# Deeper prefetch in the two attention phases: earlier activation loads, four split buffers, and scratch buffers shared to pay for them

A Trainium2 kernel in raw Bass, reviewed for correctness before it was run.

## The reference

~~~python
import numpy as np
import jax
import jax.numpy as jnp
def _softmax(x, axis=-1):
    return jax.nn.softmax(x, axis=axis)
def _gelu(x):
    return jax.nn.gelu(x, approximate=True)
def _silu(x):
    return jax.nn.silu(x)
def _sigmoid(x):
    return jax.nn.sigmoid(x)
def _layernorm(x, axis=-1, eps=1e-05):
    m = jnp.mean(x, axis=axis, keepdims=True)
    v = jnp.var(x, axis=axis, keepdims=True)
    return (x - m) / jnp.sqrt(v + eps)
def _scatter_add(tgt, idx, src, axis=0):
    return tgt.at[idx].add(src)
def _segment_sum(src, seg, n):
    return jax.ops.segment_sum(src, seg, n)
kernel_name = 'mk_recurrent_d2_jaxref_r8_2af2d1'
def setup_inputs(seed: int=0):
    np.random.seed(seed)
    _w = jnp.asarray
    def _L0_attn_setup():
        import jax, jax.numpy as jnp
        import numpy as np
        HEADS = 16
        def _binarize(W):
            alpha = jnp.mean(jnp.abs(W), axis=tuple(range(1, W.ndim)), keepdims=True)
            B = W + jax.lax.stop_gradient(jnp.sign(W) - W)
            return alpha * B
        def _binlinear(x, W, b):
            Wb = _binarize(W)
            return jnp.einsum('btc,oc->bto', x, Wb) + b
        key = jax.random.key(seed)
        ks = jax.random.split(key, 9)
        dim = 128
        B, T = (4, 256)
        inp = {'x': jax.random.normal(ks[0], (B, T, dim), jnp.float32), 'Wq': jax.random.normal(ks[1], (dim, dim), jnp.float32) * 0.02, 'bq': jax.random.normal(ks[2], (dim,), jnp.float32) * 0.02, 'Wk': jax.random.normal(ks[3], (dim, dim), jnp.float32) * 0.02, 'bk': jax.random.normal(ks[4], (dim,), jnp.float32) * 0.02, 'Wv': jax.random.normal(ks[5], (dim, dim), jnp.float32) * 0.02, 'bv': jax.random.normal(ks[6], (dim,), jnp.float32) * 0.02, 'Wp': jax.random.normal(ks[7], (dim, dim), jnp.float32) * 0.02, 'bp': jax.random.normal(ks[8], (dim,), jnp.float32) * 0.02}
        return inp
    _L0_attn_in = _L0_attn_setup()
    def _L0_ffn_setup():
        import jax, jax.numpy as jnp
        import numpy as np
        B, S, H = (4, 256, 128)
        D = 256
        E = 8
        K = 2
        key = jax.random.key(seed)
        ks = jax.random.split(key, 8)
        w = lambda k, shape: jax.random.normal(k, shape, jnp.float32) * 0.02
        return {'hidden_states': jax.random.normal(ks[0], (B, S, H), jnp.float32), 'gate_w': w(ks[1], (H, E)), 'w_gate': w(ks[2], (E, H, D)), 'w_up': w(ks[3], (E, H, D)), 'w_down': w(ks[4], (E, D, H)), 'ws_gate': w(ks[5], (H, D)), 'ws_up': w(ks[6], (H, D)), 'ws_down': w(ks[7], (D, H))}
    _L0_ffn_in = _L0_ffn_setup()
    def _L1_attn_setup():
        import jax, jax.numpy as jnp
        import numpy as np
        import math
        B, L, D_MODEL = (2, 256, 128)
        NUM_HEADS = 16
        FEATURE_DIM = 16
        HEAD_DIM = D_MODEL // NUM_HEADS
        EPS = 1e-12
        def taylor_exp(x):
            d = x.shape[-1]
            r2 = math.sqrt(2.0)
            rd = math.sqrt(d)
            rrd = math.sqrt(rd)
            x2 = (x[..., :, None] * x[..., None, :]).reshape(*x.shape[:-1], d * d) / r2
            ones = jnp.ones_like(x[..., :1])
            return jnp.concatenate([ones, x / rrd, x2 / rd], axis=-1)
        key = jax.random.key(seed)
        k0, k1, k2, k3, k4 = jax.random.split(key, 5)
        hidden_states = jax.random.normal(k0, (B, L, D_MODEL), dtype=jnp.float32)
        s = 1.0 / math.sqrt(D_MODEL)
        Wq = jax.random.normal(k1, (FEATURE_DIM * NUM_HEADS, D_MODEL), dtype=jnp.float32) * s
        Wk = jax.random.normal(k2, (FEATURE_DIM * NUM_HEADS, D_MODEL), dtype=jnp.float32) * s
        Wv = jax.random.normal(k3, (NUM_HEADS * HEAD_DIM, D_MODEL), dtype=jnp.float32) * s
        Wo = jax.random.normal(k4, (D_MODEL, NUM_HEADS * HEAD_DIM), dtype=jnp.float32) * s
        return {'hidden_states': hidden_states, 'Wq': Wq, 'Wk': Wk, 'Wv': Wv, 'Wo': Wo}
    _L1_attn_in = _L1_attn_setup()
    def _L1_ffn_setup():
        import jax, jax.numpy as jnp
        import numpy as np
        B, S, DIM = (4, 512, 128)
        BASE_COUPLING = 0.1
        NUM_CYCLES = 3
        def _gelu(x):
            return jax.nn.gelu(x, approximate=False)
        def _coupling_net(h, w1, b1, w2, b2, w3, b3, w4, b4):
            h = _gelu(h @ w1 + b1)
            h = _gelu(h @ w2 + b2)
            h = _gelu(h @ w3 + b3)
            return jax.nn.sigmoid(h @ w4 + b4)
        def _global_net(h, w1, b1, w2, b2, w3, b3):
            h = _gelu(h @ w1 + b1)
            h = _gelu(h @ w2 + b2)
            return jax.nn.sigmoid(h @ w3 + b3)
        def _twist(x):
            o_r, o_i, p_r, p_i = jnp.split(x, 4, axis=-1)
            return jnp.concatenate([p_r, -p_i, -o_r, o_i], axis=-1)
        key = jax.random.key(seed)
        ks = jax.random.split(key, 9)
        d = DIM
        def w(k, fan_in, fan_out):
            return jax.random.normal(k, (fan_in, fan_out), dtype=jnp.float32) / np.sqrt(fan_in).astype(np.float32)
        inp = {'x': jax.random.normal(ks[0], (B, S, d), dtype=jnp.float32)}
        cn_dims = [(d, d), (d, d // 2), (d // 2, d // 4), (d // 4, 1)]
        for i, (a, b) in enumerate(cn_dims):
            inp[f'cn_w{i + 1}'] = w(ks[1 + i], a, b)
            inp[f'cn_b{i + 1}'] = jnp.zeros((b,), dtype=jnp.float32)
        gc_dims = [(d, d // 2), (d // 2, d // 4), (d // 4, 1)]
        for i, (a, b) in enumerate(gc_dims):
            inp[f'gc_w{i + 1}'] = w(ks[5 + i], a, b)
            inp[f'gc_b{i + 1}'] = jnp.zeros((b,), dtype=jnp.float32)
        inp['adaptive_range'] = jnp.full((1,), 0.2, dtype=jnp.float32)
        return inp
    _L1_ffn_in = _L1_ffn_setup()
    _d = {'L0_attn_x': _L0_attn_in['x'], 'L0_attn_Wq': _L0_attn_in['Wq'], 'L0_attn_bq': _L0_attn_in['bq'], 'L0_attn_Wk': _L0_attn_in['Wk'], 'L0_attn_bk': _L0_attn_in['bk'], 'L0_attn_Wv': _L0_attn_in['Wv'], 'L0_attn_bv': _L0_attn_in['bv'], 'L0_attn_Wp': _L0_attn_in['Wp'], 'L0_attn_bp': _L0_attn_in['bp'], 'L0_ffn_gate_w': _L0_ffn_in['gate_w'], 'L0_ffn_w_gate': _L0_ffn_in['w_gate'], 'L0_ffn_w_up': _L0_ffn_in['w_up'], 'L0_ffn_w_down': _L0_ffn_in['w_down'], 'L0_ffn_ws_gate': _L0_ffn_in['ws_gate'], 'L0_ffn_ws_up': _L0_ffn_in['ws_up'], 'L0_ffn_ws_down': _L0_ffn_in['ws_down'], 'L1_attn_Wq': _L1_attn_in['Wq'], 'L1_attn_Wk': _L1_attn_in['Wk'], 'L1_attn_Wv': _L1_attn_in['Wv'], 'L1_attn_Wo': _L1_attn_in['Wo'], 'L1_ffn_cn_w1': _L1_ffn_in['cn_w1'], 'L1_ffn_cn_b1': _L1_ffn_in['cn_b1'], 'L1_ffn_cn_w2': _L1_ffn_in['cn_w2'], 'L1_ffn_cn_b2': _L1_ffn_in['cn_b2'], 'L1_ffn_cn_w3': _L1_ffn_in['cn_w3'], 'L1_ffn_cn_b3': _L1_ffn_in['cn_b3'], 'L1_ffn_cn_w4': _L1_ffn_in['cn_w4'], 'L1_ffn_cn_b4': _L1_ffn_in['cn_b4'], 'L1_ffn_gc_w1': _L1_ffn_in['gc_w1'], 'L1_ffn_gc_b1': _L1_ffn_in['gc_b1'], 'L1_ffn_gc_w2': _L1_ffn_in['gc_w2'], 'L1_ffn_gc_b2': _L1_ffn_in['gc_b2'], 'L1_ffn_gc_w3': _L1_ffn_in['gc_w3'], 'L1_ffn_gc_b3': _L1_ffn_in['gc_b3'], 'L1_ffn_adaptive_range': _L1_ffn_in['adaptive_range']}
    _x0 = _d['L0_attn_x']
    _d['L0_attn_x'] = jax.random.normal(jax.random.fold_in(jax.random.key(seed), 1), (8, 512, 128), dtype=_x0.dtype)
    del _x0
    return _d
def reference(L0_attn_x, L0_attn_Wq, L0_attn_bq, L0_attn_Wk, L0_attn_bk, L0_attn_Wv, L0_attn_bv, L0_attn_Wp, L0_attn_bp, L0_ffn_gate_w, L0_ffn_w_gate, L0_ffn_w_up, L0_ffn_w_down, L0_ffn_ws_gate, L0_ffn_ws_up, L0_ffn_ws_down, L1_attn_Wq, L1_attn_Wk, L1_attn_Wv, L1_attn_Wo, L1_ffn_cn_w1, L1_ffn_cn_b1, L1_ffn_cn_w2, L1_ffn_cn_b2, L1_ffn_cn_w3, L1_ffn_cn_b3, L1_ffn_cn_w4, L1_ffn_cn_b4, L1_ffn_gc_w1, L1_ffn_gc_b1, L1_ffn_gc_w2, L1_ffn_gc_b2, L1_ffn_gc_w3, L1_ffn_gc_b3, L1_ffn_adaptive_range):
    def _L0_attn_ref(x, Wq, bq, Wk, bk, Wv, bv, Wp, bp):
        import jax, jax.numpy as jnp
        import numpy as np
        HEADS = 16
        def _binarize(W):
            alpha = jnp.mean(jnp.abs(W), axis=tuple(range(1, W.ndim)), keepdims=True)
            B = W + jax.lax.stop_gradient(jnp.sign(W) - W)
            return alpha * B
        def _binlinear(x, W, b):
            Wb = _binarize(W)
            return jnp.einsum('btc,oc->bto', x, Wb) + b
        B, T, C = x.shape
        H = HEADS
        Dh = C // H
        scale = Dh ** (-0.5)
        def split_heads(t):
            return t.reshape(B, T, H, Dh).transpose(0, 2, 1, 3)
        q = split_heads(_binlinear(x, Wq, bq))
        k = split_heads(_binlinear(x, Wk, bk))
        v = split_heads(_binlinear(x, Wv, bv))
        att = jnp.einsum('bhtd,bhsd->bhts', q, k) * scale
        att = jax.nn.softmax(att, axis=-1)
        y = jnp.einsum('bhts,bhsd->bhtd', att, v)
        y = y.transpose(0, 2, 1, 3).reshape(B, T, C)
        return _binlinear(y, Wp, bp)
    def _L0_ffn_ref(hidden_states, gate_w, w_gate, w_up, w_down, ws_gate, ws_up, ws_down):
        import jax, jax.numpy as jnp
        import numpy as np
        B, S, H = (4, 256, 128)
        D = 256
        E = 8
        K = 2
        b, s, h = hidden_states.shape
        x = hidden_states.reshape(-1, h)
        scores = jax.nn.softmax(x @ gate_w, axis=-1)
        topk_w, topk_idx = jax.lax.top_k(scores, K)
        topk_w = topk_w / (jnp.sum(topk_w, axis=-1, keepdims=True) + 1e-20)
        onehot = jax.nn.one_hot(topk_idx, E, dtype=x.dtype)
        w_per_expert = jnp.einsum('nke,nk->ne', onehot, topk_w)
        y = jnp.zeros_like(x)
        for e in range(E):
            hid = jax.nn.silu(x @ w_gate[e]) * (x @ w_up[e])
            y = y + w_per_expert[:, e:e + 1] * (hid @ w_down[e])
        shared = jax.nn.silu(x @ ws_gate) * (x @ ws_up) @ ws_down
        return (y + shared).reshape(b, s, h)
    def _L1_attn_ref(hidden_states, Wq, Wk, Wv, Wo):
        import jax, jax.numpy as jnp
        import numpy as np
        import math
        B, L, D_MODEL = (2, 256, 128)
        NUM_HEADS = 16
        FEATURE_DIM = 16
        HEAD_DIM = D_MODEL // NUM_HEADS
        EPS = 1e-12
        def taylor_exp(x):
            d = x.shape[-1]
            r2 = math.sqrt(2.0)
            rd = math.sqrt(d)
            rrd = math.sqrt(rd)
            x2 = (x[..., :, None] * x[..., None, :]).reshape(*x.shape[:-1], d * d) / r2
            ones = jnp.ones_like(x[..., :1])
            return jnp.concatenate([ones, x / rrd, x2 / rd], axis=-1)
        b, l, _ = hidden_states.shape
        q = (hidden_states @ Wq.T).reshape(b, l, NUM_HEADS, FEATURE_DIM).transpose(0, 2, 1, 3)
        k = (hidden_states @ Wk.T).reshape(b, l, NUM_HEADS, FEATURE_DIM).transpose(0, 2, 1, 3)
        v = (hidden_states @ Wv.T).reshape(b, l, NUM_HEADS, HEAD_DIM).transpose(0, 2, 1, 3)
        qf = taylor_exp(q)
        kf = taylor_exp(k)
        A = jnp.einsum('bhnd,bhmd->bhnm', qf, kf)
        A = jnp.tril(A)
        y = jnp.einsum('bhnm,bhme->bhne', A, v)
        z = 1.0 / (jnp.einsum('bhld,bhld->bhl', qf, jnp.cumsum(kf, axis=2)) + EPS)
        y = y * z[..., None]
        y = y.transpose(0, 2, 1, 3).reshape(b, l, NUM_HEADS * HEAD_DIM)
        return y @ Wo.T
    def _L1_ffn_ref(x, cn_w1, cn_b1, cn_w2, cn_b2, cn_w3, cn_b3, cn_w4, cn_b4, gc_w1, gc_b1, gc_w2, gc_b2, gc_w3, gc_b3, adaptive_range):
        import jax, jax.numpy as jnp
        import numpy as np
        B, S, DIM = (4, 512, 128)
        BASE_COUPLING = 0.1
        NUM_CYCLES = 3
        def _gelu(x):
            return jax.nn.gelu(x, approximate=False)
        def _coupling_net(h, w1, b1, w2, b2, w3, b3, w4, b4):
            h = _gelu(h @ w1 + b1)
            h = _gelu(h @ w2 + b2)
            h = _gelu(h @ w3 + b3)
            return jax.nn.sigmoid(h @ w4 + b4)
        def _global_net(h, w1, b1, w2, b2, w3, b3):
            h = _gelu(h @ w1 + b1)
            h = _gelu(h @ w2 + b2)
            return jax.nn.sigmoid(h @ w3 + b3)
        def _twist(x):
            o_r, o_i, p_r, p_i = jnp.split(x, 4, axis=-1)
            return jnp.concatenate([p_r, -p_i, -o_r, o_i], axis=-1)
        global_context = x.mean(axis=1, keepdims=True)
        gf = _global_net(global_context, gc_w1, gc_b1, gc_w2, gc_b2, gc_w3, gc_b3)
        out = x
        for _ in range(NUM_CYCLES):
            tf = _coupling_net(out, cn_w1, cn_b1, cn_w2, cn_b2, cn_w3, cn_b3, cn_w4, cn_b4)
            combined = 0.7 * gf + 0.3 * tf
            coupling = BASE_COUPLING + adaptive_range * (combined - 0.5) * 2.0
            out = out + coupling * _twist(out)
        return out
    x = L0_attn_x
    xn = _layernorm(x, axis=-1)
    s = _L0_attn_ref(xn, L0_attn_Wq, L0_attn_bq, L0_attn_Wk, L0_attn_bk, L0_attn_Wv, L0_attn_bv, L0_attn_Wp, L0_attn_bp)
    g = _silu(_L0_ffn_ref(xn, L0_ffn_gate_w, L0_ffn_w_gate, L0_ffn_w_up, L0_ffn_w_down, L0_ffn_ws_gate, L0_ffn_ws_up, L0_ffn_ws_down))
    x = x + s * g
    xn = _layernorm(x, axis=-1)
    s = _L1_attn_ref(xn, L1_attn_Wq, L1_attn_Wk, L1_attn_Wv, L1_attn_Wo)
    g = _silu(_L1_ffn_ref(xn, L1_ffn_cn_w1, L1_ffn_cn_b1, L1_ffn_cn_w2, L1_ffn_cn_b2, L1_ffn_cn_w3, L1_ffn_cn_b3, L1_ffn_cn_w4, L1_ffn_cn_b4, L1_ffn_gc_w1, L1_ffn_gc_b1, L1_ffn_gc_w2, L1_ffn_gc_b2, L1_ffn_gc_w3, L1_ffn_gc_b3, L1_ffn_adaptive_range))
    x = x + s * g
    return x
_drawn_inputs = setup_inputs
def setup_inputs(seed=0):
    import zlib
    import numpy as np
    out = dict(_drawn_inputs(seed))
    spreads = {'L1_ffn_cn_b1': (0.0, 2.0),
     'L1_ffn_cn_b2': (0.0, 2.0),
     'L1_ffn_cn_b3': (0.0, 2.0),
     'L1_ffn_gc_b1': (0.0, 2.0),
     'L1_ffn_gc_b2': (0.0, 2.0)}
    factors = {'L0_attn_Wq': 8.0,
     'L0_attn_bq': 8.0,
     'L0_attn_Wk': 8.0,
     'L0_attn_bk': 200.0,
     'L0_attn_Wv': 8.0,
     'L0_attn_bv': 8.0,
     'L0_attn_Wp': 8.0,
     'L0_attn_bp': 8.0,
     'L0_ffn_gate_w': 8.0,
     'L0_ffn_w_gate': 8.0,
     'L0_ffn_w_up': 8.0,
     'L0_ffn_w_down': 8.0,
     'L0_ffn_ws_gate': 8.0,
     'L0_ffn_ws_up': 8.0,
     'L0_ffn_ws_down': 8.0,
     'L1_ffn_cn_w1': 200.0,
     'L1_ffn_cn_w2': 200.0,
     'L1_ffn_cn_w3': 200.0,
     'L1_ffn_cn_w4': 200.0,
     'L1_ffn_gc_w1': 8.0,
     'L1_ffn_gc_w2': 8.0,
     'L1_ffn_gc_w3': 8.0,
     'L1_attn_Wq': 3.086,
     'L1_attn_Wk': 3.023}
    for name, (base, spread) in spreads.items():
        noise = np.random.default_rng([zlib.crc32(name.encode()), seed]).standard_normal(out[name].shape)
        drawn = base * np.exp(spread * noise) if base else spread * noise
        out[name] = jnp.asarray(drawn.astype(out[name].dtype))
    for name, factor in factors.items():
        out[name] = (out[name] * factor).astype(out[name].dtype)
    return out
~~~

## The kernel before

This version passed the check below.

Parts that the change does not touch are left out, as marked.

~~~python
from contextlib import ExitStack
import numpy as np
import concourse.bass as bass
from concourse import mybir
F32 = mybir.dt.float32
BF16 = mybir.dt.bfloat16
U32 = mybir.dt.uint32
ALU = mybir.AluOpType
ACT = mybir.ActivationFunctionType
AX_X = mybir.AxisListType.X
P = 128
C = 128
B, T = 8, 512
TT = T // P
NT = B * TT
H, DH = 16, 8
DQ1 = 16
GH = 4
NG = H // GH
STRIP = P // GH
NCOMP = C + H
STEPS = NG * TT
PAIRS = ((0, 0), (0, 1), (1, 0), (1, 1), (0, 2), (2, 0))
KROWS = 96
EPS_LN = 1e-5
EXPERTS, DFF = 8, 256
CHUNKS = DFF // P
# ... lines 28 to 52 left out
CONST_COLS = 3 * P + NG * NCOMP + P + EXPERTS * EXPERTS
def build_program(nc, io):
    with ExitStack() as whole:
        def keep(name, shape, dt=F32):
            return whole.enter_context(nc.sbuf_tensor(name, shape, dt))
        S = {}
        S["bank"] = [whole.enter_context(nc.psum_tensor(f"bank{i}", [P, T], F32)) for i in range(2)]
        S["quad"] = whole.enter_context(nc.psum_tensor("quad", [P, 4, T], F32))
        S["av"] = whole.enter_context(nc.psum_tensor("av", [P, T], F32))
        S["misc"] = whole.enter_context(nc.psum_tensor("misc", [P, T], F32))
# ... lines 63 to 86 left out
def prepare_weights(nc, io, S):
    names = ("Wq", "Wk", "Wv", "Wp")
    with ExitStack() as ctx:
        def sb(name, shape, dt=F32):
            return ctx.enter_context(nc.sbuf_tensor(name, shape, dt))
        def sem(name):
            return ctx.enter_context(nc.semaphore(name))
# ... lines 94 to 113 left out
        def _(sp):
            sp.dma_start(S["const"][:, :], io["shape_constants"]).then_inc(loaded, 16)
            for n, name in enumerate(names):
# ... lines 117 to 119 left out
                for f in range(2):
# ... lines 121 to 123 left out
                    sp.dma_start(S["bqk"][rows, n:n + 1],
                                 io["L0_attn_bq" if n == 0 else "L0_attn_bk"][rows].rearrange("(h d o) -> d h o", d=DH, o=1),
                                 allow_slow_non_contiguous=True)\
                      .then_inc(small, 16)
            sp.dma_start(S["bv"][:, :], io["L0_attn_bv"].rearrange("(o c) -> o c", o=1).broadcast_to([P, C])).then_inc(small, 16)
            sp.dma_start(S["bp"][:, :], io["L0_attn_bp"].rearrange("(o c) -> o c", o=1).broadcast_to([P, C])).then_inc(small, 16)
            for n, name in enumerate(("Wq", "Wk")):
                for k in range(2):
                    src = io["L1_attn_" + name][k * P:(k + 1) * P, :].rearrange("(h d) c -> d h c", d=DQ1)
                    sp.dma_start(w1[:, 2 * n + k, :], src).then_inc(loaded1, 16)
            for n, name in enumerate(("Wv", "Wo")):
# ... lines 135 to 137 left out
        def _(act):
# ... lines 139 to 143 left out
            act.wait_ge(turned, 2)
            act.activation(S["wT"][:, :], S["misc"][:, :], ACT.Copy).then_inc(copied, 1)
        @block.vector
        def _(dve):
# ... lines 148 to 169 left out
def layer_norm(nc, io, S, tag, source):
    x, xnT = S["x"], S["xnT"]
    with ExitStack() as ctx:
        def sb(name, shape, dt=F32):
            return ctx.enter_context(nc.sbuf_tensor(f"{tag}_{name}", shape, dt))
        def sem(name):
            return ctx.enter_context(nc.semaphore(f"{tag}_{name}"))
# ... lines 177 to 250 left out
def attention0(nc, io, S):
    scale = DH ** -0.5
    with ExitStack() as ctx:
        def sb(name, shape, dt=F32):
            return ctx.enter_context(nc.sbuf_tensor("a0_" + name, shape, dt))
        def sem(name):
            return ctx.enter_context(nc.semaphore("a0_" + name))
        xs = [sb(f"xs{i}", [C, T]) for i in range(2)]
        full = [sb(f"full{i}", [P, T]) for i in range(2)]
        rest = [sb(f"rest{i}", [P, T]) for i in range(2)]
        parts = [sb(f"parts{i}", [P, 3, T], BF16) for i in range(2)]
        qs = [sb(f"qs{i}", [P, H, T], BF16) for i in range(2)]
        ks = [sb(f"ks{i}", [P, H, T], BF16) for i in range(2)]
# ... lines 264 to 269 left out
        rden = sb("rden", [P, 2, H])
        yn = sb("yn", [P, TT, C])
        yT = sb("yT", [C, T])
        so = sb("so", [P, TT, C])
        cleared = sem("cleared")
# ... lines 275 to 280 left out
        split = sem("split")
        stack_a, stack_b = sem("stack_a"), sem("stack_b")
        v_read = sem("v_read")
        max_mm, max_red = sem("max_mm"), sem("max_red")
# ... lines 285 to 293 left out
        bank, quad, av, misc = S["bank"], S["quad"], S["av"], S["misc"]
        wT = S["wT"]
        block = ctx.enter_context(nc.Block())
        STACK = 16 * 2 * len(PAIRS)
        @block.sync
        def _(sp):
            def known(value):
                return value if isinstance(value, int) else sp.snap(sp.to_reg(value))
            def load_xs(b, par, col):
                col = known(col)
                mine, used = known(16 * b), known(b - 1)
                wait(sp, xs_in, mine)
                wait(sp, v_mm, used)
                sp.dma_start(xs[par][:, :], S["xnT"][:, bass.ds(col, T)]).then_inc(xs_in, 16)
            def stack(b, par, half):
                done = stack_b if half else stack_a
                split_now, scores_now, before = known(2 * b + 2), known(64 * (b - 2) + 32 * (half + 1)), known(STACK * b)
                wait(sp, done, before)
                wait(sp, split, split_now)
                wait(sp, s_mm, scores_now)
                rows = slice(64 * half, 64 * half + 64)
                heads = slice(8 * half, 8 * half + 8)
                for n, (i, j) in enumerate(PAIRS):
                    for op, (dst, part) in enumerate(((qs, i), (ks, j))):
                        src = parts[op][rows, part, :]
                        sp.dma_start(dst[par][DH * n:DH * (n + 1), heads, :], src).then_inc(done, 16)
            def max_rows(b, par, half):
                split_now, before = known(2 * b + half + 1), known(48 * (2 * b + half))
                wait(sp, mrows, before)
                wait(sp, ns_done, split_now)
                for i in range(3):
                    sp.dma_start(qs[par][KROWS + i:KROWS + i + 1, 8 * half:8 * half + 8, :],
                                 nparts[:, i, :]).then_inc(mrows, 16)
            def store_s(b, tile0):
                tile0, summed, before = known(tile0), known(b + 1), known(16 * b)
                wait(sp, so_out, before)
                wait(sp, so_done, summed)
                sp.dma_start(S["s"][:, bass.ds(tile0, TT), :], so[:, :, :]).then_inc(so_out, 16)
            def main(i, par, n):
                max_rows(i, par, 1)
                if n <= 5:
                    load_xs(i + 2, par, (i + 2) * T)
                if n >= 1:
                    store_s(i - 1, (i - 1) * TT)
                if n <= 5:
                    stack(i + 2, par, 0)
                if n <= 6:
                    max_rows(i + 1, 1 - par, 0)
                if n <= 5:
                    stack(i + 2, par, 1)
            sp.wait_ge(cleared, 3)
            sp.wait_ge(onesset, 1)
            load_xs(0, 0, 0)
            load_xs(1, 1, T)
            for b in range(2):
                stack(b, b, 0)
                stack(b, b, 1)
            max_rows(0, 0, 0)
            main(0, 0, 0)
            main(1, 1, 1)
            with sp.Fori(1, 3) as j:
                main(j * 2, 0, 2)
                main(j * 2 + 1, 1, 3)
            main(6, 0, 6)
# ... lines 358 to 361 left out
        def _(pool):
            pool.memset(qs[0][:, :, :].bitcast(U32), 0).then_inc(cleared, 1)
            pool.memset(ks[0][:, :, :].bitcast(U32), 0).then_inc(cleared, 1)
            pool.memset(qs[1][:, :, :].bitcast(U32), 0).then_inc(cleared, 1)
            def split_one(b, op):
                f, r, pt = full[op], rest[op], parts[op]
                wait(pool, qk_read, 2 * b + op + 1)
                pool.tensor_tensor(r[:, :], f[:, :], pt[:, 0, :], ALU.subtract).then_inc(rested, 1)
                pool.tensor_tensor(pt[:, 1, :], f[:, :], pt[:, 0, :], ALU.subtract).then_inc(second, 1)
                wait(pool, rested, 2 * b + op + 1)
                wait(pool, second, 2 * b + op + 1)
                pool.tensor_tensor(pt[:, 2, :], r[:, :], pt[:, 1, :], ALU.subtract).then_inc(split, 1)
            for b in range(2):
                for op in range(2):
                    split_one(b, op)
            for i in range(2):
                for op in range(2):
                    split_one(i + 2, op)
            with pool.Fori(1, 3) as j:
                for n in range(2):
                    for op in range(2):
                        split_one(j * 2 + n + 2, op)
        @block.tensor
        def _(pe):
            def q_k(b, par, op):
                if op == 0:
                    wait(pe, xs_in, 16 * (b + 1))
                pe.matmul(misc[:, :], wT[:, op * C:(op + 1) * C], xs[par][:, :], start=True, stop=True)\
                  .then_inc(k_mm if op else q_mm, 1)
            def values(b, par):
                for t in range(TT):
                    last = pe.matmul(misc[:, t * P:(t + 1) * P], xs[par][:, t * P:(t + 1) * P], wT[:, 2 * C:3 * C],
                                     start=True, stop=True)
                last.then_inc(v_mm, 1)
            def max_tile(b, par, u):
                h, qt = u // TT, u % TT
                if u == 0:
                    wait(pe, stack_a, STACK * (b + 1))
                if u == 32:
                    wait(pe, stack_b, STACK * (b + 1))
                if u % 2 == 0:
                    wait(pe, max_red, 32 * b + u // 2 - 1)
# ... lines 404 to 440 left out
            def turn_y(b):
                wait(pe, yn_done, 2 * b + 2)
                for t in range(TT):
                    last = pe.transpose(misc[:, t * P:(t + 1) * P], yn[:, t, :], S["ident"])
                last.then_inc(yt_mm, 1)
            def project(b):
                wait(pe, yt_read, b + 1)
                for t in range(TT):
                    last = pe.matmul(misc[:, t * P:(t + 1) * P], yT[:, t * P:(t + 1) * P], wT[:, 3 * C:4 * C],
                                     start=True, stop=True)
                last.then_inc(pr_mm, 1)
            def finish_step(i, par, k, n):
# ... lines 453 to 457 left out
                elif k == 2:
                    turn_y(i)
                else:
                    project(i)
            def main(i, par, n):
                for t in range(STEPS):
# ... lines 464 to 481 left out
                    if t == 4 and n <= 6:
                        wait(pe, qk_read, 2 * i + 6) if n <= 5 else wait(pe, ns_done, 2 * i + 2)
                        values(i + 1, 1 - par)
                    if 5 <= t <= 8 and n >= 1:
                        if t == 5:
                            wait(pe, v_read, i + 2) if n <= 6 else wait(pe, ns_done, 2 * i + 2)
                        finish_step(i - 1, 1 - par, t - 5, n)
                    if t == 9 and n <= 6:
                        wait(pe, so_done, i) if n >= 1 else wait(pe, v_read, i + 2)
                        max_turn(i + 1, 0)
            q_k(0, 0, 0)
# ... lines 493 to 498 left out
            pe.wait_ge(qk_read, 4)
            values(0, 0)
            for u in range(4 * STEPS):
                max_tile(0, 0, u)
# ... lines 503 to 505 left out
            main(1, 1, 1)
            with pe.Fori(1, 3) as j:
                main(j * 2, 0, 2)
                main(j * 2 + 1, 1, 3)
# ... lines 510 to 516 left out
        def _(act):
            def read_qk(b, op):
                wait(act, k_mm if op else q_mm, b + 1)
                wait(act, stack_b, STACK * b)
                wait(act, split, 2 * b - 1 + op)
                act.activation(full[op][:, :], misc[:, :], ACT.Identity, bias=S["bqk"][:, op:op + 1])
                act.activation(parts[op][:, 0, :], misc[:, :], ACT.Identity, bias=S["bqk"][:, op:op + 1])\
                   .then_inc(qk_read, 1)
            def exps(b, t):
# ... lines 526 to 535 left out
            def read_yT(b):
                wait(act, yt_mm, b + 1)
                wait(act, pr_mm, b)
                act.activation(yT[:, :], misc[:, :], ACT.Copy).then_inc(yt_read, 1)
            def main(i, par, n):
                for t in range(STEPS):
# ... lines 542 to 556 left out
            main(1, 1, 1)
            with act.Fori(1, 3) as j:
                main(j * 2, 0, 2)
                main(j * 2 + 1, 1, 3)
# ... lines 561 to 645 left out
def route(nc, io, S):
    E = EXPERTS
    with ExitStack() as ctx:
        def sb(name, shape, dt=F32):
            return ctx.enter_context(nc.sbuf_tensor("r_" + name, shape, dt))
        def sem(name):
            return ctx.enter_context(nc.semaphore("r_" + name))
# ... lines 653 to 721 left out
def moe(nc, io, S):
    E = EXPERTS
    UNITS = CHUNKS * (E + 1)
    with ExitStack() as ctx:
        def sb(name, shape, dt=F32):
            return ctx.enter_context(nc.sbuf_tensor("m_" + name, shape, dt))
        def sem(name):
            return ctx.enter_context(nc.semaphore("m_" + name))
# ... lines 730 to 755 left out
        def _(sp):
# ... lines 757 to 772 left out
            def store(b, par):
                tile0, before, done = known(b * TT), known(16 * b), known(b + 1)
                wait(sp, x_out, before)
                wait(sp, x_done, done)
                sp.dma_start(S["x"][:, bass.ds(tile0, TT), :], xo[par][:, :, :]).then_inc(x_out, 16)
            load(0, 0)
# ... lines 779 to 792 left out
        def _(pe):
# ... lines 794 to 831 left out
            sequence(1, 1)
            with pe.Fori(1, B // 2) as j:
                for par in range(2):
                    sequence(j * 2 + par, par)
        @block.scalar
        def _(act):
# ... lines 838 to 846 left out
            sequence(1, 1)
            with act.Fori(1, B // 2) as j:
                for par in range(2):
                    sequence(j * 2 + par, par)
        @block.vector
        def _(dve):
            def weigh(b, par, e):
                wait(dve, wb_mm, 8 * b + e + 1)
                wait(dve, u_mm, UNITS * b + 2 * e if e >= 2 else UNITS * b - 2 + 2 * e - 0)
                dve.tensor_tensor(xw[e % 2][:, :], wb_bank[:, :], xs[par][:, :], ALU.mult).then_inc(xw_done, 1)
            def finish(b, par):
                wait(dve, out_silu, b + 1)
                dve.tensor_tensor(prod[:, :, :], gated[:, :, :], st[par][:, :, :], ALU.mult).then_inc(prod_done, 1)
                wait(dve, prod_done, b + 1)
                wait(dve, x_out, 16 * (b - 1))
                dve.tensor_tensor(xo[par][:, :, :], prod[:, :, :], xt[par][:, :, :], ALU.add).then_inc(x_done, 1)
            def sequence(b, par):
                wait(dve, inputs_in, 64 * (b + 1))
# ... lines 865 to 873 left out
            sequence(1, 1)
            with dve.Fori(1, B // 2) as j:
                for par in range(2):
                    sequence(j * 2 + par, par)
def coupling(nc, io, S):
    CYCLES = 3
    D2, D3 = C // 2, C // 4
    with ExitStack() as ctx:
        def sb(name, shape, dt=F32):
            return ctx.enter_context(nc.sbuf_tensor("c_" + name, shape, dt))
        def sem(name):
            return ctx.enter_context(nc.semaphore("c_" + name))
# ... lines 886 to 913 left out
        def _(sp):
            n = 0
            for dst, name, rows in ((w1, "cn_w1", C), (w2, "cn_w2", C), (w3, "cn_w3", D2), (w4, "cn_w4", D3),
                                    (v1, "gc_w1", C), (v2, "gc_w2", D2), (v3, "gc_w3", D3)):
                if rows < C:
                    sp.wait_ge(zeroed, 1)
                sp.dma_start(dst[0:rows, :], io["L1_ffn_" + name]).then_inc(loaded, 16)
            for k, name, rows in ((B1, "cn_b1", C), (B2, "cn_b2", D2), (B3, "cn_b3", D3), (G1, "gc_b1", D2), (G2, "gc_b2", D3)):
                sp.dma_start(bias[0:rows, k:k + 1], io["L1_ffn_" + name].rearrange("(c o) -> c o", o=1)).then_inc(loaded, 16)
# ... lines 923 to 925 left out
        LOADED = 16 * 15
# ... lines 927 to 938 left out
        def _(pe):
# ... lines 940 to 947 left out
            def layer(s, n, t):
# ... lines 949 to 958 left out
                elif s == 2:
                    wait(pe, lay[1], n + 1)
                    wait(pe, lay[2], n)
                    pe.matmul(quad[0:D3, 1, :], w3[:, :], h2[:, :], start=True, stop=True).then_inc(mm[2], 1)
                else:
                    wait(pe, lay[2], n + 1)
                    wait(pe, lay[3], n)
# ... lines 966 to 973 left out
            cycle(0, True)
            with pe.Fori(1, CYCLES) as c:
                cycle(c, False)
            for k in range(3):
# ... lines 978 to 986 left out
        def _(act):
# ... lines 988 to 995 left out
            def layer(s, n, t):
# ... lines 997 to 1003 left out
                elif s == 2:
                    wait(act, mm[3], n)
                    act.activation(h3[0:D3, :], quad[0:D3, 1, :], ACT.Gelu, bias=bias[0:D3, B3:B3 + 1]).then_inc(lay[2], 1)
                else:
                    wait(act, coupled, n)
                    act.activation(tf[:, :], quad[:, 2, :], ACT.Tanh, bias=half[:, 0:1], scale=0.5).then_inc(lay[3], 1)
# ... lines 1010 to 1014 left out
            cycle(0, True)
            with act.Fori(1, CYCLES) as c:
                cycle(c, False)
            for k in range(3):
# ... lines 1019 to 1025 left out
        def _(dve):
# ... lines 1027 to 1046 left out
                wait(dve, updated, n)
                dve.tensor_tensor(delta[:, :], coup[:, :], quad[:, 3, :], ALU.mult).then_inc(delta_done, 1)
                wait(dve, delta_done, n + 1)
                dve.tensor_tensor(out[:, cols(t)], out[:, cols(t)], delta[:, :], ALU.add).then_inc(updated, 1)
            for t in range(B):
                update(t, t)
            with dve.Fori(1, CYCLES) as c:
                for t in range(B):
                    update(c * B + t, t)
            for t in range(B):
                dve.wait_ge(turned, t + 1)
                dve.tensor_copy(S["s"][:, TT * t:TT * (t + 1), :], bank[t % 2][:, :].rearrange("p (m c) -> p m c", m=TT))\
                   .then_inc(stored, 1)
def attention1(nc, io, S):
    with ExitStack() as ctx:
        def sb(name, shape, dt=F32):
            return ctx.enter_context(nc.sbuf_tensor("a1_" + name, shape, dt))
        def sem(name):
            return ctx.enter_context(nc.semaphore("a1_" + name))
        xs = [sb(f"xs{i}", [C, T]) for i in range(2)]
        full = [sb(f"full{i}", [P, T]) for i in range(2)]
        rest = [sb(f"rest{i}", [P, T]) for i in range(2)]
        parts = [sb(f"parts{i}", [P, 3, T], BF16) for i in range(2)]
        qs = [sb(f"qs{i}", [KROWS, H, T], BF16) for i in range(2)]
        ks = [sb(f"ks{i}", [KROWS, H, T], BF16) for i in range(2)]
        va = [sb(f"va{i}", [P, TT, H, STRIP]) for i in range(2)]
        vext = [sb(f"vext{i}", [P, TT, NCOMP]) for i in range(2)]
        probs = sb("probs", [P, 8, T])
        osb = [sb(f"osb{i}", [P, NG, T]) for i in range(2)]
        den = sb("den", [P, 2, H])
        rden = sb("rden", [P, 2, H])
        yn = sb("yn", [P, TT, C])
        yT = sb("yT", [C, T])
        xg = sb("xg", [P, 2, TT, C])
        prod = sb("prod", [P, TT, C])
        so = sb("so", [P, TT, C])
        zeroed, filled = sem("zeroed"), sem("filled")
        xs_in, xg_in = sem("xs_in"), sem("xg_in")
        qk_mm, qk_read, qk_cast = sem("qk_mm"), sem("qk_read"), sem("qk_cast")
        rested, second, split = sem("rested"), sem("second"), sem("split")
        stack_a, stack_b = sem("stack_a"), sem("stack_b")
        v_mm, v_read = sem("v_mm"), sem("v_read")
        s_mm, squared, masked = sem("s_mm"), sem("squared"), sem("masked")
        av_mm, o_read = sem("av_mm"), sem("o_read")
        c_mm, floored, rec, yn_done = sem("c_mm"), sem("floored"), sem("rec"), sem("yn_done")
        yt_mm, yt_read = sem("yt_mm"), sem("yt_read")
        pr_mm, prod_done, so_done, so_out = sem("pr_mm"), sem("prod_done"), sem("so_done"), sem("so_out")
        quad, av, misc = S["quad"], S["av"], S["bank"][0]
        misc2 = S["bank"][1]
        block = ctx.enter_context(nc.Block())
        STACK = 16 * 2 * len(PAIRS)
        @block.sync
        def _(sp):
            def known(value):
                return value if isinstance(value, int) else sp.snap(sp.to_reg(value))
            def load_xs(b, par):
                col, mine, used, projected = known(b * T), known(16 * b), known(b - 1), known(4 * (b - 1))
                wait(sp, xs_in, mine)
                wait(sp, qk_mm, projected)
                wait(sp, v_mm, used)
                sp.dma_start(xs[par][:, :], S["xnT"][:, bass.ds(col, T)]).then_inc(xs_in, 16)
            def load_xg(b):
                tile0, mine, used = known(b * TT), known(32 * b), known(b)
                wait(sp, xg_in, mine)
                wait(sp, so_done, used)
                sp.dma_start(xg[:, 0], S["x"][:, bass.ds(tile0, TT), :]).then_inc(xg_in, 16)
                sp.dma_start(xg[:, 1], S["s"][:, bass.ds(tile0, TT), :]).then_inc(xg_in, 16)
            def stack(b, par, half):
                done = stack_b if half else stack_a
                split_now, scores_now, before = known(4 * b + 2 + 2 * half), known(64 * (b - 2) + 32 * (half + 1)), known(STACK * b)
                wait(sp, done, before)
                wait(sp, split, split_now)
                wait(sp, s_mm, scores_now)
                heads = slice(8 * half, 8 * half + 8)
                for n, (i, j) in enumerate(PAIRS):
                    for op, (dst, part) in enumerate(((qs, i), (ks, j))):
                        sp.dma_start(dst[par][DQ1 * n:DQ1 * (n + 1), heads, :], parts[op][:, part, :]).then_inc(done, 16)
            def store(b):
                row, summed, before = known(b), known(b + 1), known(16 * b)
                wait(sp, so_out, before)
                wait(sp, so_done, summed)
                sp.dma_start(io["out"].rearrange("b (t p) c -> p b t c", p=P)[:, bass.ds(row, 1), :, :],
                             so[:, :, :]).then_inc(so_out, 16)
            def main(i, par, n):
                if n <= 5:
                    load_xs(i + 2, par)
                if n >= 1:
                    store(i - 1)
                    load_xg(i)
                if n <= 5:
                    stack(i + 2, par, 0)
                    stack(i + 2, par, 1)
            load_xs(0, 0)
            load_xs(1, 1)
            load_xg(0)
            for b in range(2):
                stack(b, b, 0)
                stack(b, b, 1)
            main(0, 0, 0)
            main(1, 1, 1)
            with sp.Fori(1, B // 2 - 1) as j:
                main(j * 2, 0, 2)
                main(j * 2 + 1, 1, 3)
            main(B - 2, 0, 6)
            main(B - 1, 1, 7)
            store(B - 1)
            sp.wait_ge(so_out, 16 * B)
        @block.gpsimd
        def _(pool):
            def split_one(c, op):
                f, r, pt = full[op], rest[op], parts[op]
                wait(pool, qk_cast, c + 1)
                pool.tensor_tensor(r[:, :], f[:, :], pt[:, 0, :], ALU.subtract).then_inc(rested, 1)
                pool.tensor_tensor(pt[:, 1, :], f[:, :], pt[:, 0, :], ALU.subtract).then_inc(second, 1)
                wait(pool, rested, c + 1)
                wait(pool, second, c + 1)
                pool.tensor_tensor(pt[:, 2, :], r[:, :], pt[:, 1, :], ALU.subtract).then_inc(split, 1)
            for b in range(4):
                for k in range(4):
                    split_one(4 * b + k, k % 2)
            with pool.Fori(1, B // 2 - 1) as j:
                for n in range(2):
                    for k in range(4):
                        split_one(8 * j + (4 * (n + 2) + k), k % 2)
        @block.tensor
        def _(pe):
            def q_k(b, par, k):
                half, op = k // 2, k % 2
                if k == 0:
                    wait(pe, xs_in, 16 * (b + 1))
                w = S["wk1T"] if op else S["wq1T"]
                wait(pe, qk_read, 4 * b + k)
                pe.matmul(misc2[:, :], w[:, half * P:(half + 1) * P], xs[par][:, :], start=True, stop=True).then_inc(qk_mm, 1)
            def values(b, par):
                for t in range(TT):
                    last = pe.matmul(misc[:, t * P:(t + 1) * P], xs[par][:, t * P:(t + 1) * P], S["wv1T"],
                                     start=True, stop=True)
                last.then_inc(v_mm, 1)
            def score(b, par, t, j):
                g, kt = t // TT, t % TT
                h, n = GH * g + j, 4 * t + j
                if t == 0 and j == 0:
                    wait(pe, stack_a, STACK * (b + 1))
                if t == 8 and j == 0:
                    wait(pe, stack_b, STACK * (b + 1))
                wait(pe, squared, 64 * b + n - 3)
                pe.matmul(quad[:, n % 4, kt * P:T], ks[par][:, h, kt * P:(kt + 1) * P], qs[par][:, h, kt * P:T],
# ... lines 1194 to 1205 left out
            def gather(b, par, pair):
                if pair == 0:
                    wait(pe, o_read, 4 * b + 4)
                for k in range(2):
                    t = 2 * pair + k
                    for kt in range(t + 1):
                        pe.matmul(misc[:, k * NCOMP:(k + 1) * NCOMP], S["tri"] if kt == t else S["ones"], vext[par][:, kt, :],
                                  start=(kt == 0), stop=False)
                    for g in range(NG):
# ... lines 1215 to 1217 left out
            def finish_step(i, par, k):
# ... lines 1219 to 1223 left out
                elif k == 2:
                    wait(pe, yn_done, 2 * i + 2)
                    for t in range(TT):
                        last = pe.transpose(misc[:, t * P:(t + 1) * P], yn[:, t, :], S["ident"])
                    last.then_inc(yt_mm, 1)
                else:
                    wait(pe, yt_read, i + 1)
                    for t in range(TT):
                        last = pe.matmul(misc[:, t * P:(t + 1) * P], yT[:, t * P:(t + 1) * P], S["wo1T"],
                                         start=True, stop=True)
                    last.then_inc(pr_mm, 1)
            def main(i, par, n):
                for t in range(STEPS):
                    for j in range(GH):
                        score(i, par, t, j)
                    if t >= 1:
                        weigh(i, par, t - 1)
                    elif n >= 1:
                        weigh(i - 1, 1 - par, STEPS - 1)
                    if n <= 5 and t in (1, 2, 11, 12):
                        q_k(i + 2, par, t - 1 if t < 8 else t - 9)
                    if 3 <= t <= 6 and n >= 1:
                        if t == 3:
                            wait(pe, v_read, 2 * i + 2)
                        finish_step(i - 1, 1 - par, t - 3)
                    if t == 7 and n <= 6:
                        wait(pe, prod_done, i) if n >= 1 else wait(pe, v_read, 2 * i + 2)
                        values(i + 1, 1 - par)
            for b in range(2):
                for k in range(4):
                    q_k(b, b, k)
            values(0, 0)
            main(0, 0, 0)
            main(1, 1, 1)
            with pe.Fori(1, B // 2 - 1) as j:
                main(j * 2, 0, 2)
                main(j * 2 + 1, 1, 3)
            main(B - 2, 0, 6)
            main(B - 1, 1, 7)
            weigh(B - 1, 1, STEPS - 1)
            for k in range(4):
                if k == 0:
                    pe.wait_ge(prod_done, B - 1)
                finish_step(B - 1, 1, k)
        @block.scalar
        def _(act):
            def read_qk(b, k):
                half, op = k // 2, k % 2
                wait(act, qk_mm, 4 * b + k + 1)
                wait(act, split, 4 * b + k - 1)
                act.activation(full[op][:, :], misc2[:, :], ACT.Copy).then_inc(qk_read, 1)
            def squares(b, t):
                kt = t % TT
# ... lines 1277 to 1287 left out
            def read_yT(b):
                wait(act, yt_mm, b + 1)
                wait(act, pr_mm, b)
                act.activation(yT[:, :], misc[:, :], ACT.Copy).then_inc(yt_read, 1)
            def main(i, par, n):
                for t in range(STEPS):
# ... lines 1294 to 1298 left out
                    if n <= 5 and t in (1, 2, 11, 12):
                        read_qk(i + 2, t - 1 if t < 8 else t - 9)
                    if t == 5 and n >= 1:
                        read_yT(i - 1)
# ... lines 1303 to 1306 left out
            main(1, 1, 1)
            with act.Fori(1, B // 2 - 1) as j:
                main(j * 2, 0, 2)
                main(j * 2 + 1, 1, 3)
            main(B - 2, 0, 6)
            main(B - 1, 1, 7)
            read_o(B - 1, 1, NG - 1)
            read_yT(B - 1)
        @block.vector
        def _(dve):
            for i in range(2):
                dve.memset(va[i][:, :, :, :].bitcast(U32), 0).then_inc(zeroed, 1)
            for i in range(2):
                dve.memset(vext[i][:, :, C:NCOMP], 1.0)
            dve.wait_ge(zeroed, 2)
            for i in range(2):
                dve.memset(va[i][:, :, :, DH:DH + 1], 1.0).then_inc(filled, 1)
            dve.wait_ge(filled, 2)
            def cast(b, k):
                half, op = k // 2, k % 2
                wait(dve, qk_read, 4 * b + k + 1)
                if half == 0:
                    wait(dve, stack_b, STACK * b)
                else:
                    wait(dve, stack_a, STACK * (b + 1))
                dve.tensor_copy(parts[op][:, 0, :], full[op][:, :]).then_inc(qk_cast, 1)
            def mask(b, t):
                kt = t % TT
                for j in range(GH):
                    n = 4 * t + j
                    block_ = probs[:, n % 8, kt * P:(kt + 1) * P]
                    wait(dve, squared, 64 * b + n + 1)
                    dve.tensor_tensor(block_, block_, S["tri"], ALU.mult).then_inc(masked, 1)
            def read_v(b, par):
                wait(dve, v_mm, b + 1)
                wait(dve, av_mm, 16 * (b - 1))
                wait(dve, c_mm, 2 * (b - 1))
                dve.tensor_copy(va[par][:, :, :, 0:DH], misc[:, :].rearrange("p (t h d) -> p t h d", t=TT, d=DH)).then_inc(v_read, 1)
                dve.tensor_copy(vext[par][:, :, 0:C], misc[:, :].rearrange("p (t c) -> p t c", t=TT)).then_inc(v_read, 1)
            def divide(b, pair):
                c = 2 * b + pair + 1
                wait(dve, c_mm, c)
                m = misc[:, 0:2 * NCOMP].rearrange("p (k n) -> p k n", k=2)
                dve.tensor_scalar(den[:, :, :], m[:, :, C:NCOMP], 2 * EPS_L1, None, ALU.add).then_inc(floored, 1)
                wait(dve, floored, c)
                dve.reciprocal(rden[:, :, :], den[:, :, :]).then_inc(rec, 1)
                wait(dve, rec, c)
                if pair == 0:
                    wait(dve, yt_mm, b)
                dve.tensor_tensor(yn[:, 2 * pair:2 * pair + 2, :].rearrange("p k (h d) -> p k h d", d=DH),
                                  m[:, :, 0:C].rearrange("p k (h d) -> p k h d", d=DH),
                                  rden[:, :, :, None].broadcast_to([P, 2, H, DH]), ALU.mult).then_inc(yn_done, 1)
            def result(b):
                wait(dve, pr_mm, b + 1)
                wait(dve, xg_in, 32 * (b + 1))
                dve.tensor_tensor(prod[:, :, :], misc[:, :].rearrange("p (t c) -> p t c", t=TT), xg[:, 1], ALU.mult).then_inc(prod_done, 1)
                wait(dve, prod_done, b + 1)
                wait(dve, so_out, 16 * b)
                dve.tensor_tensor(so[:, :, :], prod[:, :, :], xg[:, 0], ALU.add).then_inc(so_done, 1)
            def main(i, par, n):
                for t in range(STEPS):
                    mask(i, t)
                    if n <= 5 and t in (1, 2, 11, 12):
                        cast(i + 2, t - 1 if t < 8 else t - 9)
                    if t in (3, 4) and n >= 1:
                        divide(i - 1, t - 3)
# ... lines 1373 to 1381 left out
            main(1, 1, 1)
            with dve.Fori(1, B // 2 - 1) as j:
                main(j * 2, 0, 2)
                main(j * 2 + 1, 1, 3)
# ... lines 1386 to 1390 left out
_INS = ["L0_attn_x", "L0_attn_Wq", "L0_attn_bq", "L0_attn_Wk", "L0_attn_bk", "L0_attn_Wv", "L0_attn_bv", "L0_attn_Wp",
# ... lines 1392 to 1396 left out
def kernel(**inputs):
    import concourse.bacc as bacc
    from concourse.bass_utils import run_bass_kernel_spmd
    nc = bacc.Bacc("TRN2", target_bir_lowering=False, num_devices=1)
# ... lines 1401 to 1403 left out
    for name, a in arrays.items():
        io[name[3:]] = nc.dram_tensor(name, a.shape, mybir.dt.from_np(a.dtype), kind="ExternalInput").ap()
    io["out"] = nc.dram_tensor("out_0", (B, T, C), F32, kind="ExternalOutput").ap()
# ... lines 1407 to 1410 left out
~~~

## The change

The change lets the q/k projection work of later batches run further ahead. In the second attention, each of the four q/k chunks of a batch gets its own `parts` buffer, so a cast waits only for the stacking DMAs that read that buffer one batch earlier. `load_xs` runs three batches ahead, and the sync engine's queue is reordered to match. The SBUF is recovered by using one `rest`, by placing `yT` in the no longer needed `S["wT"]`, and by letting `prod` share `yn`. In the first attention, the activation load moves ahead of the second half of the max rows.

~~~diff
--- before.py
+++ after.py
@@ -329,11 +329,11 @@
                 wait(sp, so_out, before)
                 wait(sp, so_done, summed)
                 sp.dma_start(S["s"][:, bass.ds(tile0, TT), :], so[:, :, :]).then_inc(so_out, 16)
             def main(i, par, n):
-                max_rows(i, par, 1)
                 if n <= 5:
                     load_xs(i + 2, par, (i + 2) * T)
+                max_rows(i, par, 1)
                 if n >= 1:
                     store_s(i - 1, (i - 1) * TT)
                 if n <= 5:
                     stack(i + 2, par, 0)
@@ -1064,10 +1064,10 @@
         def sem(name):
             return ctx.enter_context(nc.semaphore("a1_" + name))
         xs = [sb(f"xs{i}", [C, T]) for i in range(2)]
         full = [sb(f"full{i}", [P, T]) for i in range(2)]
-        rest = [sb(f"rest{i}", [P, T]) for i in range(2)]
-        parts = [sb(f"parts{i}", [P, 3, T], BF16) for i in range(2)]
+        rest = sb("rest", [P, T])
+        parts = [sb(f"parts{i}", [P, 3, T], BF16) for i in range(4)]
         qs = [sb(f"qs{i}", [KROWS, H, T], BF16) for i in range(2)]
         ks = [sb(f"ks{i}", [KROWS, H, T], BF16) for i in range(2)]
         va = [sb(f"va{i}", [P, TT, H, STRIP]) for i in range(2)]
         vext = [sb(f"vext{i}", [P, TT, NCOMP]) for i in range(2)]
@@ -1075,11 +1075,11 @@
         osb = [sb(f"osb{i}", [P, NG, T]) for i in range(2)]
         den = sb("den", [P, 2, H])
         rden = sb("rden", [P, 2, H])
         yn = sb("yn", [P, TT, C])
-        yT = sb("yT", [C, T])
+        yT = S["wT"]
         xg = sb("xg", [P, 2, TT, C])
-        prod = sb("prod", [P, TT, C])
+        prod = yn
         so = sb("so", [P, TT, C])
         zeroed, filled = sem("zeroed"), sem("filled")
         xs_in, xg_in = sem("xs_in"), sem("xg_in")
         qk_mm, qk_read, qk_cast = sem("qk_mm"), sem("qk_read"), sem("qk_cast")
@@ -1119,56 +1119,61 @@
                 wait(sp, s_mm, scores_now)
                 heads = slice(8 * half, 8 * half + 8)
                 for n, (i, j) in enumerate(PAIRS):
                     for op, (dst, part) in enumerate(((qs, i), (ks, j))):
-                        sp.dma_start(dst[par][DQ1 * n:DQ1 * (n + 1), heads, :], parts[op][:, part, :]).then_inc(done, 16)
+                        sp.dma_start(dst[par][DQ1 * n:DQ1 * (n + 1), heads, :], parts[2 * half + op][:, part, :]).then_inc(done, 16)
             def store(b):
                 row, summed, before = known(b), known(b + 1), known(16 * b)
                 wait(sp, so_out, before)
                 wait(sp, so_done, summed)
                 sp.dma_start(io["out"].rearrange("b (t p) c -> p b t c", p=P)[:, bass.ds(row, 1), :, :],
                              so[:, :, :]).then_inc(so_out, 16)
             def main(i, par, n):
                 if n <= 5:
-                    load_xs(i + 2, par)
+                    stack(i + 2, par, 0)
                 if n >= 1:
                     store(i - 1)
                     load_xg(i)
+                if n <= 4:
+                    load_xs(i + 3, 1 - par)
                 if n <= 5:
-                    stack(i + 2, par, 0)
                     stack(i + 2, par, 1)
             load_xs(0, 0)
             load_xs(1, 1)
             load_xg(0)
-            for b in range(2):
-                stack(b, b, 0)
-                stack(b, b, 1)
+            stack(0, 0, 0)
+            stack(0, 0, 1)
+            load_xs(2, 0)
+            stack(1, 1, 0)
+            stack(1, 1, 1)
             main(0, 0, 0)
             main(1, 1, 1)
-            with sp.Fori(1, B // 2 - 1) as j:
+            with sp.Fori(1, B // 2 - 2) as j:
                 main(j * 2, 0, 2)
                 main(j * 2 + 1, 1, 3)
+            main(B - 4, 0, 4)
+            main(B - 3, 1, 5)
             main(B - 2, 0, 6)
             main(B - 1, 1, 7)
             store(B - 1)
             sp.wait_ge(so_out, 16 * B)
         @block.gpsimd
         def _(pool):
-            def split_one(c, op):
-                f, r, pt = full[op], rest[op], parts[op]
+            def split_one(c, k):
+                f, r, pt = full[k % 2], rest, parts[k]
                 wait(pool, qk_cast, c + 1)
                 pool.tensor_tensor(r[:, :], f[:, :], pt[:, 0, :], ALU.subtract).then_inc(rested, 1)
                 pool.tensor_tensor(pt[:, 1, :], f[:, :], pt[:, 0, :], ALU.subtract).then_inc(second, 1)
                 wait(pool, rested, c + 1)
                 wait(pool, second, c + 1)
                 pool.tensor_tensor(pt[:, 2, :], r[:, :], pt[:, 1, :], ALU.subtract).then_inc(split, 1)
             for b in range(4):
                 for k in range(4):
-                    split_one(4 * b + k, k % 2)
+                    split_one(4 * b + k, k)
             with pool.Fori(1, B // 2 - 1) as j:
                 for n in range(2):
                     for k in range(4):
-                        split_one(8 * j + (4 * (n + 2) + k), k % 2)
+                        split_one(8 * j + (4 * (n + 2) + k), k)
         @block.tensor
         def _(pe):
             def q_k(b, par, k):
                 half, op = k // 2, k % 2
@@ -1251,9 +1256,10 @@
                         values(i + 1, 1 - par)
             for b in range(2):
                 for k in range(4):
                     q_k(b, b, k)
-            values(0, 0)
+                if b == 0:
+                    values(0, 0)
             main(0, 0, 0)
             main(1, 1, 1)
             with pe.Fori(1, B // 2 - 1) as j:
                 main(j * 2, 0, 2)
@@ -1324,13 +1330,10 @@
             dve.wait_ge(filled, 2)
             def cast(b, k):
                 half, op = k // 2, k % 2
                 wait(dve, qk_read, 4 * b + k + 1)
-                if half == 0:
-                    wait(dve, stack_b, STACK * b)
-                else:
-                    wait(dve, stack_a, STACK * (b + 1))
-                dve.tensor_copy(parts[op][:, 0, :], full[op][:, :]).then_inc(qk_cast, 1)
+                wait(dve, stack_b if half else stack_a, STACK * b)
+                dve.tensor_copy(parts[k][:, 0, :], full[op][:, :]).then_inc(qk_cast, 1)
             def mask(b, t):
                 kt = t % TT
                 for j in range(GH):
                     n = 4 * t + j
~~~

## The check

The check is the build for the chip, then a run in the instruction-level simulator with its race detector on. The run must end, and the outputs must be finite and agree with the reference within bounds. The ways it can end:

A. it passes
B. a data race: two accesses to the same memory (SBUF, PSUM or DRAM) that nothing orders, a PSUM bank conflict among them
C. a semaphore race: a wait that different increments can meet, or an increment or clear that is not ordered with a wait and can change what the wait sees
D. deadlock or hang: instructions wait on each other for ever, whether the build finds the cycle, the simulator stops, or the run times out
E. NaN or inf turns up in an output or on the way
F. wrong values: finite, but they differ from the reference by more than the check allows
G. a read of memory that was never written or still holds another tile's data, or an access out of bounds
H. the build refuses the kernel: no space, an operand or instruction that the hardware rules do not allow, or a check of the builder such as low-precision accumulation
I. the chip stops the program with an error

## The review, before the run

**`rest`, now single (Pool).** This place deserves the least trust. Chunk c's third op reads `rest`; chunk c+1's first op writes it.
- Pool's only wait between them is `wait(pool, qk_cast, c + 1)`, for the next chunk.
- That chain leads back to `read_qk`'s `wait(act, split, 4 * b + k - 1)`. It proves that the chunk two earlier finished, not the previous one.
- With two buffers the semaphores closed this reuse. Now only Pool program order does.
- It is a write after a read on the same engine, with the same shape and partitions. Each Q7 core handles its own 16 partitions in order, so values are safe.
- The read-after-write cases keep `wait(pool, rested, c + 1)` and `wait(pool, second, c + 1)`.
- The risk is a detector that wants a semaphore even for a same-engine write after read.

**`prod = yn`.** The PE transposes read `yn` before `project`, and `result` waits `pr_mm >= b + 1`, so overwriting is ordered. The add that reads `prod` precedes the next `divide` in the DVE stream. `divide` then waits on its own later `floored` and `rec` before writing `yn`. Shapes are equal.

**`yT = S["wT"]`.** The visible readers of `wT` are attention0's projections, in an earlier block. It is 128 x 512, the shape that `misc` is copied into. `read_yT` still waits `yt_mm` and `pr_mm`.

**`parts[k]`.** Cast (b,k) waits its own half's stack semaphore at 192*b, which is batch b-1's twelve DMAs at 16 each. `stack` waits `split >= 4b+2+2*half`, so both chunks of that half are complete. The DMA source `parts[2 * half + op]` matches Pool's `parts[k]`. `full[op]` reuse is still held by the `split` wait, which also covers the cast's read.

**`xs` in attention1.** Loads 0, 1, 2 are in the prologue and i+3 for i = 0..4 gives 3..7, so each batch loads once. The parity `1 - par` is right. `load_xs(i+3)` waits `qk_mm >= 4(i+2)` and `v_mm >= i+2`, which are the last readers of that buffer. In the one-trip `Fori(1, 2)` the largest load is batch 6, within 4096 columns.

**Deadlock.**
- Prologue: `load_xs(2)` needs `v_mm >= 1`. PE now runs `values(0, 0)` straight after batch 0's q/k, before batch 1's.
- Steady state: `stack(i+2,0)` needs `s_mm >= 64i+32`, which is PE steps 0–7 of the same batch. Those steps need loads and stacks from earlier SP iterations only.
- `values(i+1)` at t = 7 needs `prod_done >= i`. That result uses `load_xg(i-1)` and `store(i-2)`, both from SP's previous iteration.
- `load_xs(i+3)` then waits on that t = 7. `stack(i+2,1)` needs chunks 2 and 3 at t = 11 and 12, whose input was loaded one iteration before. No cycle.

**Semaphore counts.** `stack` and `load_xs` still wait for their own previous total before issuing, so no wait can be met by a mixed set of DMA completions. Pool's chunks are 0..15, then 16..23 and 24..31.

**attention0.** `load_xs(i+2)` waits `v_mm >= i+1`, from PE's previous batch. It needed nothing from the `max_rows` it now precedes. `q_k(i)` comes before `values(i)` on PE, so the wait covers all readers of `xs[par]`.

**PSUM.** The early `values(0, 0)` writes `bank[0]`, while the q/k chunks use `bank[1]`. The next `values` waits `v_read`.

**Space.** Two more `parts` cost 6144 bytes per partition. One `rest`, `yT` and `prod` return 3 x 2048, so the total is unchanged.

**Numerics and uninitialised reads.** The arithmetic is untouched. Six stacks of 16 rows still fill all 96 rows.

Chances: A 0.62, B 0.27, C 0.02, D 0.04, E 0.01, F 0.02, G 0.01, H 0.01, I 0.00.
Forecast: A

## The result

The version failed with a data race.

~~~text
RaceCondition: Single-core race (core 0)
WRITE(a1_rest) without proper synchronization with prior op READ(a1_rest) which is Pool instruction #76, but this WRITE is only synchronized with Pool instructions through #75.
Prior Instruction I-9182 :  PL TensorTensor wait:S[a1_second]>=1 out=[dt.bfloat16@a1_parts0_set+1024:[[1536, 128], [1, 512]]] in=[dt.float32@a1_rest_set:[[512, 128], [1, 512]], dt.bfloat16@a1_parts0_set+512:[[1536, 128], [1, 512]]] op=AluOpType.subtract  update:S[a1_split]++1
Current Instruction I-9184 :  PL TensorTensor wait:S[a1_qk_cast]>=2 out=[dt.float32@a1_rest_set:[[512, 128], [1, 512]]] in=[dt.float32@a1_full1_set:[[512, 128], [1, 512]], dt.bfloat16@a1_parts1_set:[[1536, 128], [1, 512]]] op=AluOpType.subtract  update:S[a1_rested]++1
~~~

## The repair

A later version passed the same check. Against the failing version:

~~~diff
--- before.py
+++ after.py
@@ -1155,18 +1155,19 @@
             main(B - 2, 0, 6)
             main(B - 1, 1, 7)
             store(B - 1)
             sp.wait_ge(so_out, 16 * B)
         @block.gpsimd
         def _(pool):
             def split_one(c, k):
                 f, r, pt = full[k % 2], rest, parts[k]
                 wait(pool, qk_cast, c + 1)
+                wait(pool, split, c)
                 pool.tensor_tensor(r[:, :], f[:, :], pt[:, 0, :], ALU.subtract).then_inc(rested, 1)
                 pool.tensor_tensor(pt[:, 1, :], f[:, :], pt[:, 0, :], ALU.subtract).then_inc(second, 1)
                 wait(pool, rested, c + 1)
                 wait(pool, second, c + 1)
                 pool.tensor_tensor(pt[:, 2, :], r[:, :], pt[:, 1, :], ALU.subtract).then_inc(split, 1)
             for b in range(4):
                 for k in range(4):
                     split_one(4 * b + k, k)
             with pool.Fori(1, B // 2 - 1) as j:
@@ -1349,19 +1350,19 @@
             def divide(b, pair):
                 c = 2 * b + pair + 1
                 wait(dve, c_mm, c)
                 m = misc[:, 0:2 * NCOMP].rearrange("p (k n) -> p k n", k=2)
                 dve.tensor_scalar(den[:, :, :], m[:, :, C:NCOMP], 2 * EPS_L1, None, ALU.add).then_inc(floored, 1)
                 wait(dve, floored, c)
                 dve.reciprocal(rden[:, :, :], den[:, :, :]).then_inc(rec, 1)
                 wait(dve, rec, c)
                 if pair == 0:
-                    wait(dve, yt_mm, b)
+                    wait(dve, so_done, b)
                 dve.tensor_tensor(yn[:, 2 * pair:2 * pair + 2, :].rearrange("p k (h d) -> p k h d", d=DH),
                                   m[:, :, 0:C].rearrange("p k (h d) -> p k h d", d=DH),
                                   rden[:, :, :, None].broadcast_to([P, 2, H, DH]), ALU.mult).then_inc(yn_done, 1)
             def result(b):
                 wait(dve, pr_mm, b + 1)
                 wait(dve, xg_in, 32 * (b + 1))
                 dve.tensor_tensor(prod[:, :, :], misc[:, :].rearrange("p (t c) -> p t c", t=TT), xg[:, 1], ALU.mult).then_inc(prod_done, 1)
                 wait(dve, prod_done, b + 1)
                 wait(dve, so_out, 16 * b)
~~~

## Which parts matter

Each of these was run through the same check:

- only the part of the repair at lines 1164 to 1164 (from `pool.tensor_tensor(r[:, :], f[:, :], pt[:, 0, :], ALU.subtract).then_i`) of the failing version: passed the check
- only the part of the repair at lines 1358 to 1358 (from `wait(dve, yt_mm, b)`) of the failing version: failed with a data race, as before

## Why

**The fault.** Chunk c of the q/k split uses three Pool operations. The first writes `rest`, the second writes `pt[:, 1, :]`, and the third reads `rest` and increments `split`.

The change replaced two buffers, `rest[op]`, by one: `f, r, pt = full[k % 2], rest, parts[k]`. Chunk c+1's first operation therefore overwrites what chunk c's third operation reads. Between that read and that write, Pool's only wait is the next chunk's `wait(pool, qk_cast, c + 1)`.

**What that wait proves.** `qk_cast` comes from the DVE cast, which waits on `qk_read`. ACT's `read_qk` waits `split` at `4 * b + k - 1`, which is c − 1 for chunk c. That covers the third operations of chunks 0 to c − 2 only.

With two buffers the previous user of `rest[c % 2]` was chunk c − 2, so the chain was exactly long enough. With one buffer the previous user is chunk c − 1, and the chain is one short.

The relaxed cast does not help. It waits `stack_a` or `stack_b` at `STACK * b`, so on the stacks of batch b − 1. Those need `split` at 4b − 2 and 4b. Chunk 4b would need 4b, but reaches only 4b − 2 through `stack_a`. Chunk 4b + 2 would need 4b + 2, but reaches only 4b.

**The message.** The reader waits `a1_second` at 1, so c + 1 = 1 and it is chunk 0's third operation, on `parts0`. The writer waits `a1_qk_cast` at 2, so it is chunk 1's first operation, on `full1` and `parts1`. For chunk 1 the ACT wait asks for `split` at 0, which orders nothing.

The latest Pool completion that Pool has waited for is that of chunk 0's second operation, through `second`. This fits "only synchronized with Pool instructions through #75", with the read as #76. The tool does not print what #75 is.

**The repair.** `wait(pool, split, c)` holds chunk c's first operation until all c earlier third operations have completed. The increments come from earlier Pool instructions, so the wait cannot close a cycle. It puts a real order between the read and the write; it does not merely hide the pair from the checker. The run with only this line passed.

**What had nothing to do with it.** Replacing `wait(dve, yt_mm, b)` by `wait(dve, so_done, b)` concerns `prod = yn`. Alone, it failed with the race as before, and the other line passed without it.

The passing run shows that the checker accepts the original order there. `divide` waits on `floored` and `rec`, which come from DVE instructions later than the add that reads `prod`. The new wait states that order directly and still implies the old one, through `pr_mm`.

**Not settled.** The tool stopped at the first pair. By the arithmetic the gap recurs at every chunk boundary, but no run shows the later ones. Restoring two `rest` buffers would also close it by the same arithmetic, at 2048 bytes per partition, which would first have to be freed elsewhere; not run.

## On a chip

Probably only the checker objects, though no chip run is shown. The Trainium skill's GPSIMD Engine Reference says each core serves its own 16 partitions and starts the next instruction after finishing its share of the one before; the stale read it reports is of partitions that a different core wrote. Here both operations cover the same 128 partitions, so each core overwrites only what it has itself read; that this is harmless is inferred from that page, not measured.

## The review in hindsight

The review named the exact cause and then forecast another letter. It wrote "Now only Pool program order does" and even "The risk is a detector that wants a semaphore even for a same-engine write after read", but gave A 0.62 and B 0.27.

The sentence "Each Q7 core handles its own 16 partitions in order, so values are safe." is not shown wrong, but it answers only whether the numbers come out right. The check also runs a race detector. What went wrong is the weighing: the review gave no evidence that program order would satisfy the detector, yet rated a pass more than twice as likely as a race.

The printed code suggested otherwise. In `coupling`, the DVE executes `wait(dve, updated, n)` before writing `delta`, whose previous reader is the DVE add of unit n − 1. That is a same-engine write after read, closed by a semaphore. The review's own finding, that two buffers matched a `split` chain two chunks long, showed that the old code had closed this hazard as well.

Its judgement of `prod = yn` was right: `divide` waits on its later `floored` and `rec`, and the run with only the `rest` wait passed. The remaining areas it called safe raised no report in that run either.

## What to carry to other kernels

When a change cuts the number of buffers, recompute for each reuse how many trips back the existing waits reach; a chain that covers trip c − 2 suits two buffers and is one short for one. Under this race detector, program order on Pool did not order this write after an earlier read, so find the semaphore that follows the reader's completion. For `yn` the detector accepted waits on later DVE instructions, `floored` and `rec`; elsewhere check that the later instruction cannot complete before the reader, as a DMA issued from the same engine can.
